# A change to a kernel

A Trainium2 kernel in Tile. Each change is traced through the code before it is run; then its result is given, and at the end why.

## The inputs

From the reference program:

~~~python
kernel_name = 'mk_conv_preact_d4_conv_nchw128_3cdb8c'
~~~

The reference program's inputs, by name, type and shape:

~~~text
x: float32 [2, 128, 56, 56]
L0_conv_w_qkv: float32 [384, 128]
L0_conv_w_proj: float32 [128, 128]
L0_conv_b_proj: float32 [128]
L0_conv_ln_g: float32 [128]
L0_conv_ln_b: float32 [128]
L1_conv_weight: float32 [128, 128, 3, 3]
L1_conv_bias: float32 [128]
L2_conv_router_w: float32 [512, 8]
L2_conv_w1: float32 [8, 512, 2048]
L2_conv_w2: float32 [8, 1024, 512]
L3_conv_f_in_w: float32 [512, 128]
L3_conv_f_conv_w: float32 [256, 4]
L3_conv_f_conv_b: float32 [256]
L3_conv_f_xproj_w: float32 [40, 256]
L3_conv_f_dt_w: float32 [256, 8]
L3_conv_f_dt_b: float32 [256]
L3_conv_f_Alog: float32 [256, 16]
L3_conv_f_D: float32 [256]
L3_conv_f_out_w: float32 [128, 256]
L3_conv_b_in_w: float32 [512, 128]
L3_conv_b_conv_w: float32 [256, 4]
L3_conv_b_conv_b: float32 [256]
L3_conv_b_xproj_w: float32 [40, 256]
L3_conv_b_dt_w: float32 [256, 8]
L3_conv_b_dt_b: float32 [256]
L3_conv_b_Alog: float32 [256, 16]
L3_conv_b_D: float32 [256]
L3_conv_b_out_w: float32 [128, 256]
L3_conv_fuse_w: float32 [128, 256]
L3_conv_ln_w: float32 [128]
L3_conv_ln_b: float32 [128]
~~~

## The kernel

This version passes the check below. Parts that the changes do not touch are left out, as marked.

~~~python
from contextlib import ExitStack
import concourse.bass as bass
import concourse.tile as tile
from concourse import mybir
from concourse.masks import make_identity
from concourse._compat import with_exitstack
F32 = mybir.dt.float32
AF = mybir.ActivationFunctionType
ALU = mybir.AluOpType
AX = mybir.AxisListType
PSUM = bass.MemoryType.PSUM
EXP_LN = "natural_log_exp_and_others"
P = 128
NB = 2
# ... lines 15 to 17 left out
NBLK = N // BLK
# ... lines 19 to 116 left out
def agent_attention(net, wide=None, conv=None):
# ... lines 118 to 120 left out
    tiles = [(m, min(P, N - m)) for m in range(0, N, P)]
    with ExitStack() as ctx:
        one = ctx.enter_context(tc.tile_pool(name="l0_one", bufs=1))
        kq = ctx.enter_context(tc.tile_pool(name="l0_kq", bufs=3))
        work = ctx.enter_context(tc.tile_pool(name="l0_work", bufs=2))
# ... lines 126 to 334 left out
def short_attention(net, wide, conv):
# ... lines 336 to 339 left out
    tiles = [(m, min(P, N - m)) for m in range(0, N, P)]
    STEPS = len(tiles)
    SUM = 5
    with ExitStack() as ctx:
        one = ctx.enter_context(tc.tile_pool(name="l0_one", bufs=1))
        work = ctx.enter_context(tc.tile_pool(name="l0_work", bufs=2))
# ... lines 346 to 350 left out
            def tile(self, shape, dtype, name, tag):
                return bank(name)
# ... lines 353 to 368 left out
        ends = one.tile([P, 2, NB, NBLK], F32, name="ends")
        asum = one.tile([T, NB, NBLK, 4 * heads], F32, name="asum")
        conv.load(one.tile([P, N], F32, name="cw", tag="k1")[:, : 9 * P], banks)
# ... lines 372 to 437 left out
        class Block:
# ... lines 439 to 528 left out
            def divide(self):
# ... lines 530 to 532 left out
                nc.vector.tensor_reduce(ends[:, 0, self.m.b, self.k : self.k + 1], rec, AX.X, ALU.max)
                nc.vector.tensor_reduce(ends[:, 1, self.m.b, self.k : self.k + 1], rec, AX.X, ALU.min)
# ... lines 535 to 595 left out
        after = {
            4: "divide",
            6: "project",
            8: "measure",
            10: "normalize",
            13: "turn_back",
# ... lines 602 to 606 left out
        with tc.manual_schedule(engines={E.PE, E.Activation, E.DVE}):
# ... lines 608 to 663 left out
            for n, (v, op, cmp, limit) in enumerate(
                (
                    (ends[:, 0].rearrange("p b k -> p (b k)"), ALU.max, ALU.is_gt, 1e20),
                    (ends[:, 1].rearrange("p b k -> p (b k)"), ALU.min, ALU.is_lt, 1e-30),
                    (aflat, ALU.max, ALU.is_gt, 1e30),
                    (aflat, ALU.min, ALU.is_lt, 1e-20),
                )
            ):
                size = v.shape[0]
                nc.vector.tensor_reduce(worst[:size, n : n + 1], v, AX.X, op)
                nc.vector.tensor_single_scalar(bad[:size, n : n + 1], worst[:size, n : n + 1], limit, cmp)
            total = net.small.tile([P, 1], F32, name="bad_sum", tag="bad_sum")
            nc.vector.tensor_reduce(total, bad, AX.X, ALU.add)
            w_ps = bank("w_ps")
            nc.tensor.matmul(w_ps[0:1, 0:1], full[:, 0:1], total, start=True, stop=True)
            nc.vector.tensor_single_scalar(wide, w_ps[0:1, 0:1], 0.5, ALU.is_gt)
    return [0]
PAD = HW + 2
class Conv3x3:
    def __init__(self, net, keep):
        self.net = net
        self.wt = keep.tile([P, 9, P], F32, name="cwt")
        self.bias = net.column("L1_conv_bias")
        self.norms = {}
    def load(self, raw, ps):
        net = self.net
        w = raw.rearrange("f (c k) -> f c k", k=9)
        net.nc.gpsimd.dma_start(w, net.a["L1_conv_weight"].rearrange("f c i j -> f c (i j)"))
        for k in range(9):
            net.transposed(self.wt[:, k, :], w[:, :, k], ps, "mm")
    def norm(self, b, ps, tag):
        self.norms[b] = self.net.group_norm(b, ps, tag)
    def pad(self, b, pad, k):
        nc = self.net.nc
        p3 = pad.rearrange("c (h w) -> c h w", w=PAD)
        r0 = 1 + k * ROWS
        edges = [p3[:, r0 : r0 + ROWS, 0], p3[:, r0 : r0 + ROWS, PAD - 1]]
        if k == 0:
            edges.append(p3[:, 0, :])
        if k == NBLK - 1:
            edges.append(p3[:, PAD - 1, :])
        for edge in edges:
            nc.gpsimd.memset(edge, 0.0)
        self.net.normed(
            p3[:, r0 : r0 + ROWS, 1 : PAD - 1],
            self.net.xb(b, k).rearrange("c (h w) -> c h w", w=HW),
            self.norms[b],
        )
    def block(self, b, k, pad, acc):
        net, nc = self.net, self.net.nc
        p3 = pad.rearrange("c (h w) -> c h w", w=PAD)
        for n in range(9):
            i, j = divmod(n, 3)
            nc.tensor.matmul(
                acc[:, :BLK].rearrange("f (r w) -> f r w", w=HW),
                self.wt[:, n, :],
                p3[:, k * ROWS + i : k * ROWS + i + ROWS, j : j + HW],
                start=n == 0,
                stop=n == 8,
            )
        nc.vector.scalar_tensor_tensor(net.xb(b, k), acc[:, :BLK], self.bias, net.xb(b, k), ALU.add, ALU.add)
        net.take_stats(b, k)
SLOTS = 128
TILES = 32
class PatchExperts:
    def __init__(self, net, keep):
        self.net, self.keep = net, keep
        self.experts, self.hidden = 8, 1024
        self.half = HW // 2
        self.tok = self.half * self.half
        self.toks = NB * self.tok
        self.nt = self.toks // T
    def place(self, b, q):
        v = self.net.x[:, b, :].rearrange("c (h p w r) -> c p r h w", p=2, r=2, w=self.half)
        return v[:, q // 2, q % 2]
    def route(self, dram, wpool):
        net, nc, a = self.net, self.net.nc, self.net.a
        tc = net.tc
        experts, half, tok, toks, nt = self.experts, self.half, self.tok, self.toks, self.nt
        I32 = mybir.dt.int32
        keep = self.keep
        self.xd = dram.tile([toks, 512], F32, name="xd")
        self.os = dram.tile([TILES * SLOTS, 512], F32, name="os")
# ... lines 747 to 752 stand in the diff
            def wide(v):
                return v.unsqueeze(2).to_broadcast(shape)
            rank = one.tile([T, experts], F32, name="rank")
            for e in range(experts):
                nc.gpsimd.memset(rank[:, e : e + 1], float(experts - e))
            rank3 = rank.unsqueeze(1).to_broadcast(shape)
            before = one.tile([T, T], F32, name="before")
            nc.gpsimd.memset(before, 1.0)
            nc.gpsimd.affine_select(
                out=before, in_=before, compare_op=ALU.is_gt, fill=0.0, base=0, pattern=[[1, T]], channel_multiplier=-1
            )
            every = one.tile([T, P], F32, name="every")
            nc.gpsimd.memset(every, 1.0)
            step = one.tile([P, experts, nt], F32, name="step")
            nc.gpsimd.memset(step, 1.0)
            nc.gpsimd.memset(step[:, :, 0:1], 0.0)
            def count(name, n, by=1, down=0, parts=P):
                t = one.tile([parts, n], F32, name=name)
                nc.gpsimd.iota(
                    t, pattern=[[by, n]], base=0, channel_multiplier=down, allow_small_or_imprecise_dtypes=True
                )
                return t
            count_to = count("count_to", TILES)
            slot_of = count("slot_of", SLOTS, parts=T)
            token = count("token", nt, by=T, down=1, parts=T)
            most = -(-toks // SLOTS)
            floor = one.tile([P, most], F32, name="floor")
            nc.gpsimd.tensor_scalar(floor, count_to[:, :most], float(SLOTS), 0.0, ALU.mult, ALU.add)
            xq = wpool.tile([P, 4, 2 * self.hidden], F32, name="xq", tag="w1")
            lg = one.tile(shape, F32, name="lg")
            for b in range(NB):
                mr = net.group_norm(b, ps, "tr")
                for q in range(4):
                    net.normed(
                        xq[:, q, b * tok : (b + 1) * tok].rearrange("c (h w) -> c h w", w=half), self.place(b, q), mr
                    )
                l_ps = ps.tile([P, 512], F32, name="l_ps", tag="tr")
                some = range(b * nt // NB, (b + 1) * nt // NB)
                for n, t in enumerate(some):
                    for q in range(4):
                        nc.tensor.matmul(
                            l_ps[:T, n * experts : (n + 1) * experts],
                            xq[:, q, t * T : (t + 1) * T],
                            rw[:, q, :],
                            start=q == 0,
                            stop=q == 3,
                        )
                nc.vector.tensor_copy(
                    lg[:, some[0] : some[-1] + 1, :],
                    l_ps[:T, : len(some) * experts].rearrange("t (n e) -> t n e", e=experts),
                )
                for t in some:
                    tp = ps.tile([P, 512], F32, name="xt_ps", tag="tr")
                    for q in range(4):
                        nc.tensor.transpose(tp[:T, q * P : (q + 1) * P], xq[:, q, t * T : (t + 1) * T], net.ident)
                    xt = one.tile([T, 512], F32, name="xt", tag="xt", bufs=4)
                    nc.scalar.copy(xt, tp[:T, :])
                    nc.sync.dma_start(self.xd[t * T : (t + 1) * T, :], xt)
            pr = one.tile(shape, F32, name="pr")
            red = one.tile([T, nt], F32, name="red")
            nc.vector.tensor_reduce(red, lg, AX.X, ALU.max)
            nc.vector.tensor_tensor(pr, lg, wide(red), ALU.subtract)
            nc.scalar.activation(pr, pr, AF.Exp)
            sm = one.tile([T, nt], F32, name="sm")
            nc.vector.tensor_reduce(sm, pr, AX.X, ALU.add)
            nc.vector.reciprocal(sm, sm)
            nc.vector.tensor_tensor(pr, pr, wide(sm), ALU.mult)
            tops, hots = [], []
            for n in range(2):
                top = one.tile([T, nt], F32, name=f"top{n}")
                nc.vector.tensor_reduce(top, pr, AX.X, ALU.max)
                hot = one.tile(shape, F32, name=f"hot{n}")
                nc.vector.tensor_tensor(hot, pr, wide(top), ALU.is_equal)
                nc.vector.tensor_tensor(hot, hot, rank3, ALU.mult)
                lead = one.tile([T, nt], F32, name=f"lead{n}")
                nc.vector.tensor_reduce(lead, hot, AX.X, ALU.max)
                nc.vector.tensor_tensor(hot, hot, wide(lead), ALU.is_equal)
                if n == 0:
                    nc.vector.scalar_tensor_tensor(
                        pr.rearrange("t n e -> t (n e)"),
                        hot.rearrange("t n e -> t (n e)"),
                        -2.0,
                        pr.rearrange("t n e -> t (n e)"),
                        ALU.mult,
                        ALU.add,
                    )
                tops.append(top)
                hots.append(hot)
            both = one.tile(shape, F32, name="both")
            nc.vector.tensor_add(both, hots[0], hots[1])
            flat = both.rearrange("t n e -> t (n e)")
            tot = ps.tile([P, 512], F32, name="tot", tag="tr")
            nc.tensor.matmul(tot[:, : nt * experts], every, flat, start=True, stop=True)
            pre = ps.tile([P, 512], F32, name="pre", tag="tr")
            nc.tensor.matmul(pre[:T, : nt * experts], before, flat, start=True, stop=True)
            by_e = one.tile([P, experts, nt], F32, name="by_e")
            nc.vector.tensor_copy(by_e, tot[:, : nt * experts].rearrange("p (n e) -> p e n", e=experts))
            upto = one.tile([P, experts, nt], F32, name="upto")
            nc.vector.tensor_tensor_scan(
                upto.rearrange("p e n -> p (e n)"),
                step.rearrange("p e n -> p (e n)"),
                by_e.rearrange("p e n -> p (e n)"),
                0.0,
                ALU.mult,
                ALU.add,
            )
            over = one.tile([P, experts, most], F32, name="over")
            nc.vector.tensor_tensor(
                over,
                upto[:, :, nt - 1 : nt].to_broadcast([P, experts, most]),
                floor.unsqueeze(1).to_broadcast([P, experts, most]),
                ALU.is_gt,
            )
            tiles = one.tile([P, experts], F32, name="tiles")
# ... lines 867 to 872 stand in the diff
                ends.unsqueeze(1).to_broadcast([P, TILES, experts]),
                count_to.unsqueeze(2).to_broadcast([P, TILES, experts]),
                ALU.is_le,
            )
            whose = one.tile([P, TILES], F32, name="whose")
            nc.vector.tensor_reduce(whose, past, AX.X, ALU.add)
            self.whose = keep.tile([P, TILES], I32, name="whose_i")
            nc.vector.tensor_scalar_min(self.whose, whose, float(experts - 1))
            nc.vector.tensor_sub(upto, upto, by_e)
            start = one.tile([P, experts], F32, name="start")
            nc.vector.tensor_sub(start, ends, tiles)
            nc.vector.tensor_scalar_mul(start, start, float(SLOTS))
            slot = one.tile(shape, F32, name="slot")
            nc.vector.tensor_tensor(
                slot,
                pre[:T, : nt * experts].rearrange("t (n e) -> t n e", e=experts),
                upto[:T].rearrange("p e n -> p n e"),
                ALU.add,
            )
            nc.vector.tensor_tensor(slot, slot, start[:T].unsqueeze(1).to_broadcast(shape), ALU.add)
            total = one.tile([T, nt], F32, name="total")
            nc.vector.tensor_add(total, tops[0], tops[1])
            nc.vector.reciprocal(total, total)
            self.slots = []
            inv = ps.tile([P, 512], F32, name="inv", tag="tr")
            room = wpool.tile([P, self.hidden // P, 512], F32, name="room", tag="w2").rearrange("p j d -> p (j d)")
            is_slot = room[:T, : nt * SLOTS].rearrange("t (n s) -> t n s", s=SLOTS)
            what = room[:T, nt * SLOTS : nt * (SLOTS + 2 * TILES)].rearrange("t (n h j) -> t n h j", h=2, j=TILES)
            for n in range(2):
                nc.vector.tensor_tensor(hots[n], hots[n], slot, ALU.mult)
                at = one.tile([T, nt], F32, name=f"at{n}")
                nc.vector.tensor_reduce(at, hots[n], AX.X, ALU.add)
                at_i = keep.tile([T, nt], I32, name=f"at_i{n}")
                nc.vector.tensor_copy(at_i, at)
                self.slots.append(at_i)
                nc.vector.tensor_mul(tops[n], tops[n], total)
                tile_i = one.tile([T, nt], I32, name=f"tile_i{n}")
                nc.vector.tensor_single_scalar(tile_i, at_i, 7, ALU.logical_shift_right)
                tile_f = one.tile([T, nt], F32, name=f"tile_f{n}")
                nc.vector.tensor_copy(tile_f, tile_i)
                low = one.tile([T, nt], F32, name=f"low{n}")
                nc.vector.scalar_tensor_tensor(low, tile_f, -float(SLOTS), at, ALU.mult, ALU.add)
                nc.vector.tensor_tensor(
                    is_slot,
                    slot_of.unsqueeze(1).to_broadcast([T, nt, SLOTS]),
                    low.unsqueeze(2).to_broadcast([T, nt, SLOTS]),
                    ALU.is_equal,
                )
                by_tile = [T, nt, TILES]
                nc.vector.tensor_tensor(
                    what[:, :, 0, :],
                    count_to[:T].unsqueeze(1).to_broadcast(by_tile),
                    tile_f.unsqueeze(2).to_broadcast(by_tile),
                    ALU.is_equal,
                )
                nc.vector.tensor_tensor(
                    what[:, :, 1, :], what[:, :, 0, :], tops[n].unsqueeze(2).to_broadcast(by_tile), ALU.mult
                )
                nc.vector.tensor_tensor(
                    what[:, :, 0, :], what[:, :, 0, :], token.unsqueeze(2).to_broadcast(by_tile), ALU.mult
                )
                for t in range(nt):
                    nc.tensor.matmul(
                        inv[:, : 2 * TILES],
                        is_slot[:, t, :],
                        what[:, t].rearrange("t h j -> t (h j)"),
                        start=n == 0 and t == 0,
                        stop=n == 1 and t == nt - 1,
                    )
            self.whom = keep.tile([P, TILES], I32, name="whom")
            nc.vector.tensor_copy(self.whom, inv[:, :TILES])
            self.share = keep.tile([P, TILES], F32, name="share")
            nc.vector.tensor_copy(self.share, inv[:, TILES : 2 * TILES])
    def rows_of(self, out, table, at, limit):
        self.net.nc.gpsimd.indirect_dma_start(
            out=out,
            out_offset=None,
            in_=table,
            in_offset=bass.IndirectOffsetOnAxis(ap=at, axis=0),
            bounds_check=limit - 1,
            oob_is_err=False,
        )
    def run(self, wpool, work, ps):
        net, nc, a = self.net, self.net.nc, self.net.a
        experts, hidden, toks = self.experts, self.hidden, self.toks
# ... lines 958 to 973 stand in the diff
            xc = work.tile([P, 4, SLOTS], F32, name="xs_c", tag="xs_c")
            nc.vector.tensor_copy(xc.rearrange("c q s -> c (q s)"), tp)
            he = work.tile([SLOTS, hidden], F32, name="he", tag="he")
            for c in range(2):
                parts = []
                for part in (1, 0):
                    h_ps = ps.tile([P, 512], F32, name="h_ps", tag="h", bufs=4)
                    f0 = part * hidden + c * 512
                    for q in range(4):
                        nc.tensor.matmul(h_ps, xc[:, q, :], w1[:, q, f0 : f0 + 512], start=q == 0, stop=q == 3)
                    parts.append(h_ps)
                sg = work.tile([SLOTS, 512], F32, name="sg", tag="sg")
                nc.scalar.activation(sg, parts[0], AF.Sigmoid)
                nc.vector.tensor_mul(he[:, c * 512 : (c + 1) * 512], parts[1], sg)
            return he
        def down(j, he, w2):
            ht = work.tile([P, nj, SLOTS], F32, name="ht", tag="ht")
            for c in range(2):
                tp = ps.tile([P, 512], F32, name="he_ps", tag="tr")
                for i in range(4):
                    f0 = (4 * c + i) * P
                    nc.tensor.transpose(tp[:, i * P : (i + 1) * P], he[:, f0 : f0 + P], net.ident)
                to = ht[:, 4 * c : 4 * c + 4, :].rearrange("k j s -> k (j s)")
                if c == 0:
                    nc.scalar.copy(to, tp)
                else:
                    nc.vector.tensor_copy(to, tp)
            o_ps = ps.tile([P, 512], F32, name="o_ps", tag="o")
            for i in range(nj):
                nc.tensor.matmul(o_ps, ht[:, i, :], w2[:, i, :], start=i == 0, stop=i == nj - 1)
# ... lines 1004 to 1017 stand in the diff
        for k in range(self.nt // NB):
            t = b * self.nt // NB + k
            gs = []
            for n in range(2):
                g = gathered(f"g{n}")
                self.rows_of(g, self.os, self.slots[n][:, t : t + 1], TILES * SLOTS)
                gs.append(g)
            nc.vector.tensor_add(gs[0], gs[0], gs[1])
            tp = bank("y_ps")
            for q in range(4):
                nc.tensor.transpose(
                    tp[:, q * T : (q + 1) * T], gs[0].rearrange("t (c q) -> t q c", q=4)[:, q, :], net.ident[:T, :T]
                )
            r0 = k * (T // half)
            for q in range(4):
                xv = self.place(b, q)[:, r0 : r0 + T // half, :]
                nc.vector.tensor_tensor(
                    xv, xv, tp[:, q * T : (q + 1) * T].rearrange("c (h w) -> c h w", w=half), ALU.add
                )
            net.take_stats(b, k)
def every_e(net, pool, n):
    t = pool.tile([P, n], F32, name="ones_e")
    net.nc.gpsimd.memset(t, 1.0)
    return t
MAMBA_STATES, MAMBA_RANK, MAMBA_TAPS = 16, 8, 4
POOLED = {"f": (1, 4, 6), "b": (1, 4)}
class MambaWeights:
    def __init__(self, net, one, nat, bank):
        nc, a = net.nc, net.a
        S, R, K = MAMBA_STATES, MAMBA_RANK, MAMBA_TAPS
        PAIRS = S // 2
        H = P // 2
        LOW = R + 2 * S
        class Banks:
            def tile(self, shape, dtype, name, tag):
                return bank(name)
        ps = Banks()
        class Way:
            pass
        ways = self.ways = []
        fw = nat.tile([P, 2, P], F32, name="fw")
        nc.scalar.dma_start(fw, a["L3_conv_fuse_w"].rearrange("o (m c) -> o m c", m=2))
        for n, d in enumerate("fb"):
            def of(name, d=d):
                return a[f"L3_conv_{d}_{name}"]
            w = Way()
            w.d = d
            w.pooled = POOLED[d]
            win = nat.tile([P, 4, P], F32, name=f"{d}_in", tag="nat_in")
            nc.scalar.dma_start(win, of("in_w").rearrange("(m o) c -> o m c", o=P))
            taps = nat.tile([P, 2, K], F32, name=f"{d}_conv", tag="nat_conv")
            nc.scalar.dma_start(taps, of("conv_w").rearrange("(m p) k -> p m k", p=P))
            w.conv = one.tile([P, 2, K, P], F32, name=f"{d}_conv_t")
            w.gate = one.tile([P, 2, P], F32, name=f"{d}_gate_t")
            for m in range(2):
                scaled = nat.tile([P, K, P], F32, name=f"{d}_scaled", tag="nat_scaled")
                for k in range(K):
                    nc.vector.tensor_scalar_mul(scaled[:, k, :], win[:, m, :], taps[:, m, k : k + 1])
                    net.transposed(w.conv[:, m, k, :], scaled[:, k, :], ps, "mm")
                net.transposed(w.gate[:, m, :], win[:, 2 + m, :], ps, "mm")
            xp = nat.tile([LOW, 2, P], F32, name=f"{d}_xp", tag="nat_xp")
            nc.scalar.dma_start(xp, of("xproj_w").rearrange("o (m c) -> o m c", m=2))
            w.xp_t = one.tile([P, 2, LOW], F32, name=f"{d}_xp_t")
            dw = nat.tile([P, 2, R], F32, name=f"{d}_dw", tag="nat_dw")
            nc.scalar.dma_start(dw, of("dt_w").rearrange("(m p) r -> p m r", p=P))
            w.dt_t = one.tile([R, 2, P], F32, name=f"{d}_dt_t")
            ow = nat.tile([P, 2, P], F32, name=f"{d}_ow", tag="nat_ow")
            nc.scalar.dma_start(ow, of("out_w").rearrange("o (m c) -> o m c", m=2))
            w.out_t = one.tile([P, 2, P], F32, name=f"{d}_out_t")
            ft = nat.tile([P, P], F32, name=f"{d}_ft", tag="nat_ft")
            net.transposed(ft, fw[:, n, :], ps, "mm")
            for m in range(2):
                net.transposed(w.xp_t[:, m, :], xp[:, m, :], ps, "mm")
                net.transposed(w.dt_t[:, m, :], dw[:, m, :], ps, "mm")
                o_ps = ps.tile([P, 512], F32, name="fo_ps", tag="mm")
                nc.tensor.matmul(o_ps[:, :P], ow[:, m, :], ft, start=True, stop=True)
                nc.vector.tensor_copy(w.out_t[:, m, :], o_ps[:, :P])
            w.A = one.tile([P, PAIRS, 4], F32, name=f"{d}_A")
            for s in range(2):
                src = of("Alog").rearrange("(q c) (j s) -> s c j q", c=H, s=2)
# ... lines 1098 to 1122 left out
def mamba_pair(net, out, wts, combine):
# ... lines 1124 to 1138 left out
    with ExitStack() as ctx:
        work = ctx.enter_context(tc.tile_pool(name="l3_work", bufs=2))
        dram = ctx.enter_context(tc.tile_pool(name="l3_dram", bufs=3, space=bass.MemoryType.DRAM))
# ... lines 1142 to 1390 left out
        for n, blk in enumerate(blocks):
# ... lines 1392 to 1413 left out
            else:
                before = blocks[n - 1]
# ... lines 1416 to 1419 left out
                book(at + 14, lambda blk=blk, before=before: silu(blk, before))
# ... lines 1421 to 1442 left out
        fetches, waiting = [], []
# ... lines 1444 to 1494 left out
def layers(tc, a, out, wide, attention):
    with ExitStack() as ctx:
        net = Net(ctx, tc, a)
        keep = ctx.enter_context(tc.tile_pool(name="keep2", bufs=1, side="right"))
        with tc.tile_pool(name="l1_keep", bufs=1) as taps:
            conv = Conv3x3(net, taps)
            done = attention(net, wide, conv)
            dram = ctx.enter_context(tc.tile_pool(name="l2_dram", bufs=1, space=bass.MemoryType.DRAM))
            experts = PatchExperts(net, keep)
            one = ctx.enter_context(tc.tile_pool(name="l3_one", bufs=1, side="right"))
            with tc.tile_pool(name="l2_w", bufs=2) as wpool:
                with tc.tile_pool(name="l1_ps", bufs=2, space=PSUM) as ps, tc.tile_pool(name="l1", bufs=2) as nat:
                    if 0 not in done:
                        conv.load(nat.tile([P, 9 * P], F32, name="cw"), ps)
                    for b in range(NB):
                        if b not in done:
                            pad = wpool.tile([P, 4, 2048], F32, name=f"pad{b}", tag="w1").rearrange("p q f -> p (q f)")
# ... lines 1512 to 1517 left out
                    experts.route(dram, wpool)
                    wts = MambaWeights(net, one, nat, lambda name: ps.tile([P, 512], F32, name=name, tag="mm"))
                with tc.tile_pool(name="l2_work", bufs=2, reuse_waits="tile") as work, tc.tile_pool(
                    name="l2_ps", bufs=2, space=PSUM
                ) as ps:
                    experts.run(wpool, work, ps)
        mamba_pair(net, out, wts, experts.combine)
@with_exitstack
def network(ctx: ExitStack, tc: tile.TileContext, a: dict, out: bass.AP):
    keep = ctx.enter_context(tc.tile_pool(name="keep", bufs=1))
    wide = keep.tile([1, 1], mybir.dt.int32, name="wide")
    layers(tc, a, out, wide, short_attention)
    with tc.If(tc.nc.values_load(wide[0:1, 0:1], min_val=0, max_val=1) > 0):
# ... lines 1531 to 1551 left out
~~~

## The check

Each version is built for the chip and then run in the instruction-level simulator with its race detector on. The run must end, and the outputs must be finite and agree with the reference within bounds. A version can fail by a data race, a semaphore race, a deadlock, NaN or inf, wrong values, a read of memory that it has not written, or a refusal by the build. The simulator fills memory that was never written with NaN and refuses most reads of bytes that still belong to an earlier tile. Tile gives a tile its slot at its first write; tiles of one tag take their slots in the order in which the code first writes them, while other ready work may be reordered; a deadlock over slots is found when the kernel is built. The race detector takes semaphore waits and drains, with what follows from them, as order. Queue order serves between TensorE's matmuls and transposes, except in the row-tile case below; on another engine it does not order a compute instruction's write after an earlier compute instruction's read, whatever the distance. It also counts as data races, when nothing orders them, two engines on one PSUM bank and 32-partition quadrant, reads included; two matmuls from different row tiles of one tiling mode into one bank and quadrant; and two Pool instructions in which different Q7 cores both read or both write the same 16 partitions, the cores being counted from each operand's start partition. A wait on an engine's compute instruction covers its earlier compute instructions. Most reads of SBUF or PSUM bytes last written under another tensor's name are refused, padding included.

## Change 1, to the kernel above

~~~diff
--- before.py
+++ after.py
@@ -747,6 +747,11 @@
         with tc.tile_pool(name="l2_route", bufs=1) as one, tc.tile_pool(
             name="l2_route_ps", bufs=2, space=PSUM
         ) as ps:
+            self.fewest = -(-toks // SLOTS)
+            none = one.tile([SLOTS, 512], F32, name="none")
+            nc.gpsimd.memset(none, 0.0)
+            for j in range(self.fewest, TILES):
+                nc.scalar.dma_start(self.os[j * SLOTS : (j + 1) * SLOTS, :], none)
             rw = one.tile([P, 4, experts], F32, name="rw")
             nc.gpsimd.dma_start(rw, a["L2_conv_router_w"].rearrange("(c q) e -> c q e", q=4))
             shape = [T, nt, experts]
@@ -867,6 +872,9 @@
             nc.vector.tensor_reduce(tiles, over, AX.X, ALU.add)
             ends = one.tile([P, experts], F32, name="ends")
             nc.vector.tensor_tensor_scan(ends, every_e(net, one, experts), tiles, 0.0, ALU.mult, ALU.add)
+            more = keep.tile([1, 1], I32, name="more")
+            nc.vector.tensor_scalar_add(more, ends[0:1, experts - 1 : experts], -float(self.fewest))
+            self.more = more
             past = one.tile([P, TILES, experts], F32, name="past")
             nc.vector.tensor_tensor(
                 past,
@@ -958,16 +966,21 @@
         nj = hidden // P
         w1s = a["L2_conv_w1"].rearrange("e (c q) f -> e c q f", q=4)
         w2s = a["L2_conv_w2"].rearrange("e (j k) d -> e k j d", k=P)
-        def weights(j):
-            e = nc.sync.value_load(self.whose[0:1, j : j + 1], min_val=0, max_val=experts - 1)
+        def expert(j):
+            return bass.ds(nc.sync.value_load(self.whose[0:1, j : j + 1], min_val=0, max_val=experts - 1), 1)
+        def up_weights(e):
             w1 = wpool.tile([P, 4, 2 * hidden], F32, name="w1", tag="w1")
-            nc.sync.dma_start(w1, w1s[bass.ds(e, 1)].rearrange("o c q f -> (o c) q f"))
+            nc.sync.dma_start(w1, w1s[e].rearrange("o c q f -> (o c) q f"))
+            return w1
+        def down_weights(e):
             w2 = wpool.tile([P, nj, 512], F32, name="w2", tag="w2")
-            nc.sync.dma_start(w2, w2s[bass.ds(e, 1)].rearrange("o k j d -> (o k) j d"))
-            return w1, w2
-        def up(j, w1):
+            nc.sync.dma_start(w2, w2s[e].rearrange("o k j d -> (o k) j d"))
+            return w2
+        def gather(j):
             xr = work.tile([SLOTS, 512], F32, name="xr", tag="xr", bufs=4)
             self.rows_of(xr, self.xd, self.whom[:, j : j + 1], toks)
+            return xr
+        def up(j, w1, xr):
             tp = ps.tile([P, 512], F32, name="xr_ps", tag="tr")
             for q in range(4):
                 nc.tensor.transpose(tp[:, q * P : (q + 1) * P], xr[:, q * P : (q + 1) * P], net.ident)
@@ -1004,14 +1017,29 @@
             ot = work.tile([SLOTS, 512], F32, name="ot", tag="ot")
             nc.scalar.mul(ot, o_ps, self.share[:, j : j + 1])
             nc.scalar.dma_start(self.os[j * SLOTS : (j + 1) * SLOTS, :], ot)
+        more = nc.values_load(self.more[0:1, 0:1], min_val=0, max_val=TILES - self.fewest)
         last = None
-        for j in range(TILES):
-            w1, w2 = weights(j)
-            he = up(j, w1)
+        for j in range(self.fewest):
+            e = expert(j)
+            w1, w2 = up_weights(e), down_weights(e)
+            he = up(j, w1, gather(j))
             if last is not None:
                 down(*last)
             last = (j, he, w2)
-        down(*last)
+        e0 = expert(self.fewest)
+        first = up_weights(e0)
+        xrs = {j: gather(j) for j in range(self.fewest, self.fewest + 3)}
+        before = last
+        for n in net.tc.Switch(more, TILES - self.fewest + 1):
+            last = before
+            for j in range(self.fewest, self.fewest + n):
+                e = e0 if j == self.fewest else expert(j)
+                w1 = first if j == self.fewest else up_weights(e)
+                w2 = down_weights(e)
+                he = up(j, w1, xrs[j] if j in xrs else gather(j))
+                down(*last)
+                last = (j, he, w2)
+            down(*last)
     def combine(self, b, gathered, bank):
         net, nc = self.net, self.net.nc
         half = self.half
~~~

### Trace

1. The hunks in order.
- Hunk 1 (`route`): sets `self.fewest`, adds `none` [128, 512] F32 in `l2_route`, a Pool memset of it, and Activation-queue DMAs of it into rows of `self.os` for j from `fewest` to 31.
- Hunk 2: adds `more` [1, 1] I32 in `keep2`, written by VectorE from `ends[0:1, 7:8]`.
- Hunk 3 (`run`): splits `weights` into `expert`, `up_weights` and `down_weights`, and takes the `xr` gather out of `up`. Tags `w1`, `w2`, `xr` keep their shapes and bufs (2, 2, 4).
- Hunk 4: loads `more`, runs tiles 0..fewest-1 unconditionally, prefetches one `w1` and three `xr`, then runs a `Switch` over the remaining count.

2. The constants. HW and T stand in omitted lines, so the sizes are inferred. `tiles` with `min(P, N - m)` and `net.ident[:T, :T]` suggest that N is not a multiple of 128 and T is under 128. HW = 56 fits everything printed: half 28, tok 784, toks 1568, T = 112, nt = 14, `TILES` = 32. Two choices per token give 3136 rows over 8 experts; the sum of ceilings is at least 25 and at most floor((3136 + 8·127)/128) = 32, which equals `TILES`. Then `fewest` = ceil(1568/128) = 13. The true minimum is 25, so 13 is a loose lower bound. Is a loose bound wrong? No: the remaining count is 12 to 19, inside 0..19.

3. `none`. `nc.gpsimd.memset(none, 0.0)` writes all 128 partitions before the DMAs read it. Trips are j = 13 (rows 1664..1791), j = 22 (2816..2943) and j = 31 (3968..4095). The source is 128 × 512 and so is the target. `self.os` is created before the pool opens. These DMAs issue from ACT, so they are HWDGE with no cast and no transpose. Tile tracks the read of `none` before its bytes are reused after pool exit.

4. Are the zero writes ordered before the later `nc.scalar.dma_start(self.os[j * SLOTS ...], ot)`? The Trainium skill states on DMA bandwidth and descriptors that one issuing queue does not order the writes of two DMAs. The order must come from a completion semaphore. Both destinations are slices of the same Tile tensor `self.os`, so Tile records the write-after-write and emits the wait. The scheduled ACT order alone is not relied upon.

5. Space. `none` costs 2048 bytes per partition in `l2_route`; `more` costs a few tens. `wpool` is 2·(32 + 16) KiB = 96 KiB. The other pools are partly omitted, so a total cannot be formed, and growth is about 2 KiB.

6. `more`. `tensor_scalar_add(more, ends[0:1, experts - 1 : experts], -13.0)` reads an fp32 value written two lines earlier by the scan; Tile supplies that wait on the same engine. Output is int32, as `whose_i` is from `tensor_scalar_min`. Values 12.0 to 19.0 convert exactly. `ends` is inclusive, since `start` is computed as `ends - tiles`, so element 7 is the total tile count. Partition 0 holds it because `every` of ones broadcasts the counts to all partitions. `over` counts at most `most` = 13 tiles per expert, enough for 1568 tokens.

7. `values_load(self.more[0:1, 0:1], ...)`. The operand has the form `network` already uses for `wide`. Bounds are 0 and 32 - 13 = 19; the loaded value fits. `more` lives in `keep2`, which outlasts `run`.

8. The static loop. Trip 0: `whose[0:1, 0:1]` gives e; w1 and w2 load; `gather(0)` writes xr before `up` transposes it; no `down`. Trip 1: `up(1)`, then `down(0)`. Trip 12: `up(12)`, `down(11)`, and last = (12, he, w2). Gather now precedes `up`, so every xr is written before its transposes.

9. Before the switch, `e0 = expert(13)`, `first` takes a w1 slot, and gathers 13, 14 and 15 take three of the four xr slots. `whose` and `whom` are complete for all 32 columns; `whose` is clamped to 7, and empty slots of `whom` are 0. No index leaves its table.

10. The cases. n = 0: only `down(12)`. n = 1: w1 = first, w2(13), up(13), down(12), then down(13). n = 12: j = 13..24, finishing with down(24). n = 19: j = 13..31. `last = before` resets at each case, so no case reads a tile made in another one. Column 31 is the last column.

11. Could slots deadlock inside a case? Take the harsh reading: tiles made outside the switch stay held until it ends. Then `first` holds one w1 slot, w2(12) and he(12) hold one slot each of two, and three xr slots are held. w1(14) uses the other slot after up(12); w1(15) waits for up(14). w2(14) is written before `down(13)` in code and must wait for w2(13), which `down(13)` releases.

12. Does `down(13)` need anything behind w2(14)? It needs he(13), w2(13), `ht`, two `tr` banks, one `o` bank and `ot`. In tag `tr` the first-write order is xr_ps(14), both he_ps of 13, xr_ps(15), and xr_ps(14) frees its bank once copied to xc(14), so 14 keeps nothing `down(13)` lacks. he(14) also waits for he(13), leaving `h` at four banks and `sg` at two slots. PSUM is 4 + 2 + 2 = 8 banks, none of it needed by `down(13)` beyond tr and o. Ready work may be scheduled ahead of he(14), so no cycle closes. xr(16) takes the fourth slot, and xr(17) waits for up(16).

13. Rows of `os`. Tiles 0..12 are always stored, tiles 13 up to the count are stored, and the rest are zero. `combine` gathers at `self.slots`, all below 128 times the count. Nothing unwritten is read, and the arithmetic for used tiles is unchanged.

14. Register and code size. The switch traces 0 + 1 + ... + 19 = 190 bodies, perhaps twice if the omitted fallback calls `layers` again. `e0` is loaded on SP and used only by SP DMAs inside cases. The definition of `Switch`, its joins of semaphores and any size limit are not visible; nothing printed shows a fault there.

15. Weighing. The riskiest accesses are tiles from before the switch used in the cases under two-slot tags; nothing `down(13)` needs waits for w2(14) or he(14), so no cycle closes. The `os` overwrite closes by Tile's tracking of one tensor. What remains is the unseen `Switch` handling and build size. The forecast is a pass, with deadlock or refusal as the remainder.

Verdict before the run: it passes the check (chance of passing: 66 in 100).

### Result

The version passed the check.

## Why change 1 passed

A near version deadlocked:

~~~text
DeadlockException: Deadlock detected!
Tile w2_8742 (needed by I-8743, InstDMACopy from kernel.py::970) is waiting for a slot of tag 'w2' (without tag= or offset=, a tile's tag is its name) of pool 'l2_w' (bufs=2); all of that tag's slots are held by w2_8472, w2_8548.
If the tiles on a line above must be live at the same time, raise bufs= for their tag or give some of them another tag.
  line 1565, in kernel: with _tile.TileContext(nc) as tc:
~~~

From that version to this one (the hunks that bear on the fault; 2 others are left out):

~~~diff
--- before.py
+++ after.py
@@ -963,11 +967,14 @@
         w1s = a["L2_conv_w1"].rearrange("e (c q) f -> e c q f", q=4)
         w2s = a["L2_conv_w2"].rearrange("e (j k) d -> e k j d", k=P)
-        def weights(j):
-            e = nc.sync.value_load(self.whose[0:1, j : j + 1], min_val=0, max_val=experts - 1)
+        def expert(j):
+            return bass.ds(nc.sync.value_load(self.whose[0:1, j : j + 1], min_val=0, max_val=experts - 1), 1)
+        def up_weights(e):
             w1 = wpool.tile([P, 4, 2 * hidden], F32, name="w1", tag="w1")
-            nc.sync.dma_start(w1, w1s[bass.ds(e, 1)].rearrange("o c q f -> (o c) q f"))
+            nc.sync.dma_start(w1, w1s[e].rearrange("o c q f -> (o c) q f"))
+            return w1
+        def down_weights(e):
             w2 = wpool.tile([P, nj, 512], F32, name="w2", tag="w2")
-            nc.sync.dma_start(w2, w2s[bass.ds(e, 1)].rearrange("o k j d -> (o k) j d"))
-            return w1, w2
+            nc.sync.dma_start(w2, w2s[e].rearrange("o k j d -> (o k) j d"))
+            return w2
         def gather(j):
             xr = work.tile([SLOTS, 512], F32, name="xr", tag="xr", bufs=4)
@@ -1014,16 +1021,20 @@
         last = None
         for j in range(self.fewest):
-            w1, w2 = weights(j)
+            e = expert(j)
+            w1, w2 = up_weights(e), down_weights(e)
             he = up(j, w1, gather(j))
             if last is not None:
                 down(*last)
             last = (j, he, w2)
-        w1, w2 = weights(self.fewest)
+        e0 = expert(self.fewest)
+        first = up_weights(e0)
         xrs = {j: gather(j) for j in range(self.fewest, self.fewest + 3)}
-        first, before = (w1, w2), last
+        before = last
         for n in net.tc.Switch(more, TILES - self.fewest + 1):
             last = before
             for j in range(self.fewest, self.fewest + n):
-                w1, w2 = first if j == self.fewest else weights(j)
+                e = e0 if j == self.fewest else expert(j)
+                w1 = first if j == self.fewest else up_weights(e)
+                w2 = down_weights(e)
                 he = up(j, w1, xrs[j] if j in xrs else gather(j))
                 down(*last)
~~~

The weak place is tag `w2` with two slots. `before = last` carries (12, he, w2) into the `Switch`, and every case reads it through its first `down(*last)`, so that slot is not free for later tiles inside the cases.

The near version also fetched tile 13's `w2` ahead, with `w1, w2 = weights(self.fewest)`, and carried it into the cases through `first, before = (w1, w2), last`. Two outside tiles then filled the tag. In a case with n of 2 or more, j = 14 calls `weights(j)` and needs a third. The message says so: w2_8742 waits while w2_8472 and w2_8548 hold all slots, likely tiles 14, 12 and 13.

The message gives the rule that a `w2` tile needs one of bufs=2 slots. That outside tiles stay held until the later cases have used them is inferred from it.

Here `w2 = down_weights(e)` runs inside the case even for j = 13; only `first = up_weights(e0)` stays ahead. One `w2` slot rotates: `down(13)` frees it, and needs nothing that waits for w2(14). The other tags also keep room: `w1` one of two, `he` one of two, `xr` one of four. Tile builds this, whereas the near version gave no program to reach a chip.

The trace in hindsight. The forecast was right. Step 11 decided it: it assumed that outside tiles stay held through the switch and counted one free slot in `w1`, `w2` and `he`. Step 12 closed the cycle by listing what `down(13)` needs. The recount agrees: 13 unconditional tiles, a remaining count of 12 to 19, 96 KiB of `l2_w`, 8 PSUM banks, 190 bodies. One detail of step 14 is false: `e0` is not used only inside the cases, since `first = up_weights(e0)` uses it before the `Switch`; that use is an SP DMA too, so the verdict does not change. Step 2's HW and T were inferred from left-out lines, and step 14 left the size and handling of `Switch` open; the pass settles that the build and simulator accept it, and a chip run is not run.

To carry over. When tiles are prefetched ahead of a `Switch` and read in its cases, count them as held through all the cases, and check that each tag keeps a slot for the tiles first written inside.
